# A change to a kernel

A Trainium2 kernel in raw Bass. Each change is traced through the code before it is run; then its result is given, and at the end why.

## The inputs

From the reference program:

~~~python
kernel_name = 'mk_seq_postln_d2_jaxref_r4_e9c903'
~~~

The reference program's inputs, by name, type and shape:

~~~text
L0_attn_x: float32 [8, 512, 256]
L0_attn_Wqkv: float32 [256, 768]
L0_attn_Wproj: float32 [256, 256]
L0_attn_bproj: float32 [256]
L0_attn_alpha: float32 [16]
L0_attn_beta: float32 [16]
L0_attn_gamma: float32 [16]
L0_attn_A: float32 [4, 32, 32]
L0_attn_Wphi1: float32 [4, 32, 16]
L0_attn_bphi1: float32 [4, 16]
L0_attn_Wphi2: float32 [4, 16, 4]
L0_attn_bphi2: float32 [4, 4]
L0_attn_Wpsi1: float32 [4, 32, 32]
L0_attn_bpsi1: float32 [4, 32]
L0_attn_ln_g: float32 [4, 32]
L0_attn_ln_b: float32 [4, 32]
L0_attn_Wpsi2: float32 [4, 32, 4]
L0_attn_bpsi2: float32 [4, 4]
L0_attn_mixing: float32 [4]
L0_attn_temp_scale: float32 []
L0_ffn_slot_query: float32 [1, 16, 256]
L0_ffn_d_Wq: float32 [256, 256]
L0_ffn_d_Wk: float32 [256, 256]
L0_ffn_d_Wv: float32 [256, 256]
L0_ffn_d_Wo: float32 [256, 256]
L0_ffn_d_bq: float32 [256]
L0_ffn_d_bk: float32 [256]
L0_ffn_d_bv: float32 [256]
L0_ffn_d_bo: float32 [256]
L0_ffn_c_Wq: float32 [256, 256]
L0_ffn_c_Wk: float32 [256, 256]
L0_ffn_c_Wv: float32 [256, 256]
L0_ffn_c_Wo: float32 [256, 256]
L0_ffn_c_bq: float32 [256]
L0_ffn_c_bk: float32 [256]
L0_ffn_c_bv: float32 [256]
L0_ffn_c_bo: float32 [256]
L0_ffn_e_ln_g: float32 [16, 256]
L0_ffn_e_ln_b: float32 [16, 256]
L0_ffn_e_W1: float32 [16, 256, 1024]
L0_ffn_e_b1: float32 [16, 1024]
L0_ffn_e_Wg: float32 [16, 256, 1024]
L0_ffn_e_bg: float32 [16, 1024]
L0_ffn_e_W2: float32 [16, 1024, 256]
L0_ffn_e_b2: float32 [16, 256]
L1_attn_Wq: float32 [256, 256]
L1_attn_Wk: float32 [256, 256]
L1_attn_Wv: float32 [256, 256]
L1_attn_Wo: float32 [256, 256]
L1_attn_gn_weight: float32 [256]
L1_attn_gn_bias: float32 [256]
L1_ffn_wqkv: float32 [2, 256, 1536]
L1_ffn_q_scale: float32 [2, 64]
L1_ffn_k_scale: float32 [2, 64]
L1_ffn_wo: float32 [2, 512, 256]
L1_ffn_ln_g: float32 [2, 256]
L1_ffn_ln_b: float32 [2, 256]
L1_ffn_w1: float32 [2, 256, 1364]
L1_ffn_b1: float32 [2, 1364]
L1_ffn_w2: float32 [2, 682, 256]
L1_ffn_b2: float32 [2, 256]
~~~

## The kernel

This version passes the check below. Parts that the changes do not touch are left out, as marked.

~~~python
import concourse.bass as bass
from concourse import mybir
from contextlib import ExitStack
F32 = mybir.dt.float32
BF16 = mybir.dt.bfloat16
ACT = mybir.ActivationFunctionType
ALU = mybir.AluOpType
AX = mybir.AxisListType
P = 128
SEQS, TOKENS, CH = 8, 512, 256
TILES = TOKENS // P
CHUNKS = CH // P
EPS = 1e-5
def split(ap, *sizes):
    names = "abcd"[:len(sizes)]
    return ap.rearrange(f"p ({' '.join(names)}) -> p {' '.join(names)}", **dict(zip(names, sizes)))
def spread(ap, shape):
    while len(ap.shape) < len(shape):
        ap = ap.unsqueeze(len(ap.shape))
    return ap.to_broadcast(list(shape))
def repeated(ap, count):
    return ap.unsqueeze(1).to_broadcast([ap.shape[0], count] + list(ap.shape[1:]))
# ... lines 23 to 25 left out
    def wait_ge(self, sem, value):
        if isinstance(sem, str):
            value += self.continues.get(sem, ("", 0))[1] if value else 0
            sem = self.s[sem]
        if value > self.seen.get(id(sem), 0):
            self.seen[id(sem)] = value
            self.e.wait_ge(sem, value)
class Chain:
    def __init__(self, sem):
        self.sem, self.n = sem, 0
    def up(self):
        self.n += 1
        return self.sem
class Ring:
    def __init__(self, banks, uses, counts):
        self.banks, self.place, self.uses, self.counts = banks, {u: n for n, u in enumerate(uses)}, uses, counts
    def bank(self, use):
        return self.banks[self.place[use] % len(self.banks)]
    def emptied(self, use):
        n = self.place[use] - len(self.banks)
        if n < 0:
            return None
        kind, unit, index = self.uses[n]
        name, per, first, step = self.counts[kind]
        return name, unit * per + index // step + first
class Columns:
    def __init__(self, arena, at, end):
        self.arena, self.at, self.end = arena, at, end
    def take(self, n):
        at = self.at
        self.at += -(-n // 16) * 16
        assert self.at <= self.end, (self.at, self.end)
        return self.arena[:, at:at + n]
UNITS, UNIT, HALF, HD1, H1 = 32, 4, 8, 16, 16
STACK, ROWS = 96, 8
LAG = 2
def tasks1():
    at = {(u, t): [] for u in range(-LAG, UNITS) for t in range(TILES)}
# ... lines 64 to 89 left out
    for n, step in enumerate(((3, 0), (3, 2), (3, 3))):
# ... lines 91 to 94 left out
MISC = ("qk", "v", "shift", "gate", "slot", "proj", "turn0", "turn1")
class Block1:
# ... lines 97 to 100 left out
    def layout1(self):
# ... lines 102 to 107 left out
        self.ex = [split(r.take(UNIT * TOKENS), UNIT, TOKENS) for _ in range(3)]
        values.append(r.take(TILES * H1 * 32))
        self.values = [split(v, TILES, H1, 32) for v in values]
        self.stack = [r.take(2 * UNIT * TOKENS // 2) for _ in range(4)]
# ... lines 112 to 124 left out
        r.at = here
        g = r.take(16 + 9 * P)
        self.wqk = split(r.take(1024), CHUNKS, H1, 2 * HD1)
# ... lines 128 to 134 stand in the diff
        self.stacks_dram = nc.dram_tensor("stacks", (2 * SEQS, 2, STACK, HALF * TOKENS), BF16).ap()
        self.shift_dram = nc.dram_tensor("shifts", (UNITS, ROWS * UNIT, TOKENS), BF16).ap()
        self.dens_dram = nc.dram_tensor("dens", (SEQS, 2, UNIT, 4 * TOKENS), F32).ap()
        self.at1 = tasks1()
        uses = [x for x in EARLY1 if x[0] in MISC]
        for u in range(-LAG, UNITS):
            for t in range(TILES):
# ... lines 142 to 155 stand in the diff
            self.tensor1_task(e, w, *task)
        before = None
        for u, t in self.steps1():
            for j in range(UNIT):
                n = u + LAG
                if n < UNITS:
                    k = (n * TILES + t) * UNIT + j
                    stack = split(self.stack[n % 4].bitcast(BF16), 2, UNIT, TOKENS)
                    w.wait_ge("a_fetch%d" % (n % 4), 32 * (n // 4 + 1))
                    if k >= 3:
                        w.wait_ge("a_m", k - 2)
                    e.matmul(self.psum[:, k % 3], stack[0:STACK, 0, j, t * P:(t + 1) * P], stack[0:STACK, 1, j, :],
                             start=True, stop=True).then_inc(s["a_max"], 1)
                if u >= 0:
# ... lines 170 to 178 stand in the diff
            before = (u, t) if u >= 0 else None
            if t == 1 and 0 <= u + 1 < UNITS:
# ... lines 181 to 184 left out
        for kind, unit, index in TAIL:
# ... lines 186 to 189 left out
    def tensor1_values(self, e, w, u, t):
        s, b, g, k = self.s, u // 4, u % 4, u * TILES + t
        ex, v, bank = self.ex[k % 3], self.values[b % 2], self.psum[:, 5 + u % 2]
        w.wait_ge("a_e", 4 * k + 4)
        w.wait_ge("a_vr", 4 * b + 4)
        if t == 0 and u >= 2:
            w.wait_ge("a_out", u - 1)
        for j in range(UNIT):
            i = e.matmul(bank[32 * j:32 * j + 32, :], v[:, t, 4 * g + j, :], ex[:, j], start=t == 0, stop=t == TILES - 1, skip_group_check=True)
        i.then_inc(s["a_av"], 1)
    def tensor1_task(self, e, w, kind, unit, index):
# ... lines 201 to 208 stand in the diff
            w.wait_ge(("s_blk", "s_met", "s_con")[emptied[1]], 1)
        elif emptied:
            w.wait_ge(*emptied)
# ... lines 212 to 259 left out
    def tensor1_gate(self, e, w, k, bank):
        s, S = self.s, self.S
# ... lines 262 to 284 left out
        elif k == 8:
            terms, place = split(psi2, 4, 4, SEQS), split(S("spread16"), 4, P)
# ... lines 287 to 289 left out
    def scalar1(self, e, w):
        s = self.s
        for task in EARLY1:
            self.scalar1_task(e, w, *task)
        for u, t in self.steps1():
            if u >= 0:
                ex = self.ex[(u * TILES + t) % 3]
                for j in range(UNIT):
                    k = (u * TILES + t) * UNIT + j
# ... lines 299 to 305 stand in the diff
                if n >= 2:
                    w.wait_ge("a_sho%d" % (n % 2), 16 * (n // 2))
                e.activation(self.rows16[n % 2][0:ROWS * UNIT], self.psum[0:ROWS * UNIT, 7], ACT.Copy).then_inc(s["a_rows"], 1)
            for task in self.at1[u, t]:
                self.scalar1_task(e, w, *task)
        for kind, unit, index in TAIL:
            if kind == "s":
                self.scalar2_slot(e, w, unit)
# ... lines 314 to 320 stand in the diff
            if n >= 6:
# ... lines 322 to 325 left out
            if index == 0:
                w.wait_ge("a_setup", 1)
                e.activation(whole, bank, ACT.Copy, scale=self.alpha[:, unit % 2:unit % 2 + 1]).then_inc(s["a_whole"], 1)
            else:
                e.activation(whole, bank, ACT.Copy).then_inc(s["a_whole"], 1)
        elif kind == "v":
# ... lines 332 to 335 left out
            e.activation(self.values[unit % 2][:, index, :, 0:HD1], split(bank[:, 0:CH], H1, HD1), ACT.Copy).then_inc(s["a_vr"], 1)
# ... lines 337 to 364 left out
        s, S = self.s, self.S
        own = self.own1 = Chain(s["a_dve"])
# ... lines 367 to 369 left out
        for task in EARLY1[:2]:
            self.vector1_task(e, w, *task)
        self.vector1_setup(e, w)
        for task in EARLY1[2:]:
            self.vector1_task(e, w, *task)
        before = None
# ... lines 376 to 382 left out
                    e.tensor_reduce(mx[:, t, j:j + 1], self.psum[:, k % 3], AX.X, ALU.max, negate=True).then_inc(s["a_m"], 1)
# ... lines 384 to 391 left out
        for kind, unit, index in TAIL:
# ... lines 393 to 397 left out
        s, S, own = self.s, self.S, self.own1
# ... lines 399 to 413 left out
    def vector1_aside(self, e, w, u):
# ... lines 415 to 418 left out
        e.tensor_copy(self.sums[b % 2][:, g * TOKENS:(g + 1) * TOKENS], self.psum[:, 5 + u % 2]).then_inc(s["a_out"], 1)
    def vector1_shift(self, e, w, n):
        s, own, g = self.s, self.own1, n % 4
        mx, rest = (split(self.maxima[n % 2][:, at:at + 16], TILES, UNIT) for at in (0, 16))
        out = self.shift16[g]
        w.wait_ge("a_m", 16 * (n + 1))
        e.tensor_tensor(mx, mx, repeated(self.S("a_beta")[:, 4 * g:4 * g + 4], TILES), ALU.subtract).then_inc(own.up(), 1)
# ... lines 426 to 430 left out
        e.tensor_tensor(rest, mx, out[:, :, 0], ALU.subtract).then_inc(own.up(), 1)
# ... lines 432 to 438 stand in the diff
            w.wait_ge("a_den_l", 16 * (unit + 1))
            e.reciprocal(self.few, self.few).then_inc(s["a_inv"], 1)
        elif kind == "scale":
# ... lines 442 to 489 left out
        s, S, own, gated = self.s, self.S, self.own1, self.s["a_gated"]
# ... lines 491 to 520 left out
    def gpsimd1(self, e, w):
        s = self.s
        own = self.ownp1 = Chain(s["a_pool"])
# ... lines 524 to 528 left out
        for n in range(4):
            stack = self.stack[n]
            w.wait_ge("a_made_p", 6 + 2 * n)
            e.memset(stack[STACK:P, 0:UNIT * TOKENS // 2], 0.0).then_inc(s["a_made_p"], 1)
            w.wait_ge("a_made_p", 7 + 2 * n)
            e.tensor_copy(split(stack.bitcast(BF16), 2, UNIT * TOKENS)[STACK:P, 1],
                          self.S("ones5")[STACK:P].to_broadcast([P - STACK, UNIT * TOKENS])).then_inc(s["a_made_p"], 1)
        w.wait_ge("a_made_p", 14)
        for task in EARLY1:
            self.gpsimd1_task(e, w, *task)
# ... lines 539 to 549 stand in the diff
            self.cut1(e, w, own, s["a_cutp"], unit, index)
        elif kind == "v" and index == 0:
            w.wait_ge("n%d" % unit, 16)
            w.wait_ge("l_small", 16)
            e.tensor_tensor(self.x_nat[:, unit], self.x_nat[:, unit], repeated(self.S("a_bproj"), TILES), ALU.add).then_inc(s["a_bias"], 1)
        elif kind == "gather":
            rows = self.sums[unit % 2][HD1:P:32]
            w.wait_ge("a_out", 4 * unit + 4)
            w.wait_ge("a_gated", 15)
            if unit:
                w.wait_ge("a_inv_s", 16 * unit)
                w.wait_ge("a_scale", 4 * unit)
            e.dma_start(self.dens_dram[unit, 0], rows).then_inc(s["a_den_s"], 16)
            w.wait_ge("a_den_s", 16 * (unit + 1))
            e.dma_start(self.few, self.dens_dram[unit, 0].rearrange("j t -> (j t)").rearrange("(p n) -> p n", p=P)).then_inc(s["a_den_l"], 16)
        elif kind == "inverse":
            w.wait_ge("a_inv", unit + 1)
            e.dma_start(self.dens_dram[unit, 1].rearrange("j t -> (j t)").rearrange("(p n) -> p n", p=P), self.few).then_inc(s["a_inv_s"], 16)
            w.wait_ge("a_inv_s", 16 * (unit + 1))
            for j in range(4):
                e.dma_start(self.dens[32 * j:32 * j + 32], self.dens_dram[unit, 1, j:j + 1].to_broadcast([32, 4 * TOKENS])).then_inc(s["a_inv_l"], 16)
        elif kind == "norm":
            w.wait_ge("a_stat", unit + 1)
            self.rsqrt(e, w, self.norm1[unit % 2], s["a_rstd"])
# ... lines 574 to 615 left out
        s, (half, g2) = self.s, divmod(u, 2)
# ... lines 617 to 638 left out
        for at, src in runs:
            e.dma_start(to[at:at + src.shape[1]].rearrange("n q t -> q n t"), src).then_inc(s["a_st%d" % index], 16)
H2, SLOTS2, EXPERTS, HIDDEN = 16, 16, 16, 1024
# ... lines 642 to 650 stand in the diff
            "k_mm", "k_kv", "c_kb", "c_vb", "c_vo", "c_cp", "c_sc", "c_sub", "c_exp", "c_rden", "c_mul", "c_turn", "c_aT", "c_av", "c_x"]
    SEMS += ["l_e%d" % n for n in range(RING2)]
    CONTINUES = {"c_stat": ("a_stat", 8), "c_rstd": ("a_rstd", 8), "c_norm": ("a_rows", 32), "c_put0": ("a_put0", 8), "c_put1": ("a_put1", 8),
                 "c_xT0": ("a_whole", 32), "c_xT1": ("a_xTa", 8)}
    def layout2(self):
        r = Columns(self.arena, self.R, self.R + 11296)
        self.work2 = [r.take(2 * TOKENS + 16) for _ in range(2)]
        self.aT2 = [split(r.take(TILES * 2 * P), TILES, 2, P) for _ in range(2)]
# ... lines 659 to 671 stand in the diff
        r = Columns(self.arena, gathered, wide)
        self.e_bias = [r.take(HIDDEN) for _ in range(2)]
        self.u2, self.g2 = r.take(HIDDEN), r.take(HIDDEN)
        r = Columns(self.arena, gathered, wide)
        self.vblk = [split(r.take(256), CHUNKS, P) for _ in range(SEQS)]
        self.hid2 = Columns(self.arena, wide, wide + HIDDEN).take(HIDDEN)
# ... lines 678 to 683 stand in the diff
        self.p2 = [split(r.take(1024), TILES, CHUNKS, P) for _ in range(2)]
        self.norm2 = [r.take(64) for _ in range(2)]
    def query(self, b):
        return self.xT[:, b - 1, :, 1:] if b else self.first_query
    def tensor2_slot(self, e, w, n):
        s, ps, a, b, c = self.s, self.psum, n, n - 1, n - 2
        if n == 0:
# ... lines 691 to 696 stand in the diff
                w.wait_ge("a_xTd", a + 1)
                if a:
# ... lines 699 to 702 left out
            if 0 <= b < SEQS:
# ... lines 704 to 706 left out
                else:
                    w.wait_ge("a_e", 512)
                for k in range(TILES):
                    i = e.transpose(ps[:, 2 + t, k * P:(k + 1) * P], split(self.work2[b % 2][:, 0:1024], 2, TOKENS)[:, t, k * P:(k + 1) * P], self.ident)
                i.then_inc(s["s_turn"], 1)
        if c >= 0:
# ... lines 713 to 720 left out
            i.then_inc(s["s_take"], 1)
    def tensor2_queries(self, e, w, units):
        for unit in units:
            b, f = QUERIES[unit]
            w.wait_ge("l_cw", 64)
            w.wait_ge("q_x", unit)
            for c in range(CHUNKS):
                i = e.matmul(self.psum[:, 7], self.W2["c_Wq"][:, c, f * P:(f + 1) * P], self.xT[:, b, c, 1:], start=c == 0, stop=c == 1)
            i.then_inc(self.s["q_mm"], 1)
    def tensor2(self, e, w):
# ... lines 731 to 763 stand in the diff
        w.wait_ge("l_eb", 32)
        for q in range(4):
# ... lines 766 to 811 left out
        for n in range(SEQS + 4):
# ... lines 813 to 837 left out
            if 0 <= c < SEQS:
                w.wait_ge("c_aT", 2 * c + 2)
                w.wait_ge("c_cp", c + 1)
                for pair in range(2):
                    if c:
                        w.wait_ge("c_x", 2 * (c - 1) + pair + 1)
# ... lines 844 to 847 left out
            if 0 <= d < SEQS:
                w.wait_ge("c_norm", d + 1)
                for k in range(CHUNKS):
                    bank = self.bank2(w, "turn%d" % k, d)
                    for t in range(TILES):
                        i = e.transpose(bank[:, t * P:(t + 1) * P], self.x_nat[:, d, t, k * P:(k + 1) * P], self.ident)
                    i.then_inc(s["c_put%d" % k], 1)
# ... lines 855 to 861 stand in the diff
        place = uses.index((kind, unit))
        if place >= 2:
            kind, unit = uses[place - 2]
            w.wait_ge(*{"vo": ("c_cp", unit + 1), "pT0": ("c_aT", 2 * unit + 1), "pT1": ("c_aT", 2 * unit + 2), "turn0": ("c_xT0", unit + 1), "turn1": ("c_xT1", unit + 1)}[kind])
        return self.psum[:, 4 + place % 2]
    @property
    def uses2(self):
        uses = []
# ... lines 870 to 872 left out
    def scalar2_slot(self, e, w, n):
        s, ps, a, b = self.s, self.psum, n, n - 1
        for t in range(2):
            if a < SEQS:
                work = split(self.work2[a % 2][:, 0:1024], 2, TOKENS)
                st = self.work2[a % 2][:, 1024:]
                w.wait_ge("s_neg", 2 * a + t + 1)
                e.activation(work[:, t], work[:, t], ACT.Exp, bias=st[:, t:t + 1], accum_out=st[:, 4 + t:5 + t]).then_inc(s["s_exp"], 1)
            if 0 <= b < SEQS:
                w.wait_ge("s_turn", 2 * b + t + 1)
                if b >= 2:
                    w.wait_ge("s_take", b - 1)
                e.activation(self.aT2[b % 2][:, :, t], split(ps[:, 2 + t], TILES, P), ACT.Copy).then_inc(s["s_aT"], 1)
    def scalar2_queries(self, e, w, units):
        for unit in units:
            b, f = QUERIES[unit]
            w.wait_ge("q_mm", unit + 1)
# ... lines 890 to 896 stand in the diff
                if q:
                    w.wait_ge("x_turn", 2 * q)
                for n in range(2):
                    w.wait_ge("x_up", 4 * q + 2 * which + n + 1)
                    e.activation(out[:, n * 512:(n + 1) * 512], ps[:, 2 * which + n], ACT.Silu).then_inc(s["x_act"], 1)
                self.scalar2_queries(e, w, self.queries_in(q, which))
            for n in range(2):
# ... lines 904 to 906 left out
                e.activation(hidT[:, 4 * n:4 * n + 4], split(ps[:, 4 + n], 4, P), ACT.Copy).then_inc(s["x_hidT"], 1)
# ... lines 908 to 942 left out
    def vector2_slot(self, e, w, n):
        s, ps, a, c = self.s, self.psum, n, n - 2
# ... lines 945 to 947 left out
        if a < SEQS:
            work = split(self.work2[a % 2][:, 0:1024], 2, TOKENS)
            st = self.work2[a % 2][:, 1024:]
            for t in range(2):
# ... lines 952 to 956 left out
                e.tensor_reduce(st[:, t:t + 1], work[:, t], AX.X, ALU.max, negate=True).then_inc(s["s_neg"], 1)
        if c >= 0:
            g_view = split(self.gathered, CHUNKS, H2, SEQS, SLOTS2)
            w.wait_ge("s_take", c + 1)
# ... lines 961 to 963 left out
        if a < SEQS:
            own = self.own1
            for t in range(2):
                w.wait_ge("s_exp", 2 * a + t + 1)
                e.reciprocal(st[:, 8 + t:9 + t], st[:, 4 + t:5 + t]).then_inc(own.up(), 1)
                w.wait_ge(own.sem, own.n)
                e.tensor_scalar(work[:, t], work[:, t], st[:, 8 + t:9 + t], None, ALU.mult).then_inc(s["s_norm"], 1)
# ... lines 971 to 1003 stand in the diff
            w.wait_ge("x_down", 2 * q + 1)
            e.tensor_copy(tmp, ps[:, 6, 0:256]).then_inc(s["x_back"], 1)
# ... lines 1006 to 1017 left out
        for n, (bias, scale) in enumerate((("c_bk", 0.25), ("c_bv", 1.0))):
# ... lines 1019 to 1027 left out
        for n in range(SEQS + 2):
# ... lines 1029 to 1035 left out
            if a < SEQS:
# ... lines 1037 to 1043 left out
                e.tensor_tensor(x.rearrange("p (g r s) -> p r g s", r=4, s=SLOTS2), scores, spread(split(mx, 4, 16), [P, 4, 16, SLOTS2]), ALU.subtract).then_inc(s["c_sub"], 1)
            if 0 <= c < SEQS:
                for pair in range(2):
                    y = self.x_nat[:, c, 2 * pair:2 * pair + 2]
                    w.wait_ge("c_av", 2 * c + pair + 1)
                    w.wait_ge("s_bias", c + 1)
                    e.tensor_tensor(y, y, split(ps[:, 6 + pair], 2, 256), ALU.add).then_inc(s["c_x"], 1)
                if c >= 2:
# ... lines 1052 to 1069 stand in the diff
            if n < SEQS:
                x = split(self.s2[n % 3][:, 0:1024], 64, SLOTS2)
                w.wait_ge("c_rden", n + 1)
                e.tensor_tensor(x, x, spread(self.s2[n % 3][:, 1152:1216], [P, 64, SLOTS2]), ALU.mult).then_inc(s["c_mul"], 1)
# ... lines 1074 to 1089 left out
    def sync2(self, e, w):
        s = self.s
# ... lines 1092 to 1105 stand in the diff
        for n, name in enumerate(("e_b1", "e_bg")):
            e.dma_start(self.e_bias[n][0:EXPERTS], self.dram[name]).then_inc(s["l_eb"], 16)
# ... lines 1108 to 1114 left out
    def expert2(self, e, o):
        m, x = ORDER2[o]
        e.dma_start(self.ring2[o % RING2], self.dram[m][x]).then_inc(self.s["l_e%d" % (o % RING2)], 16)
H3, HD3 = 8, 32
SLOTS3 = SEQS + 3
class Block3:
# ... lines 1121 to 1128 left out
    def layout3(self):
# ... lines 1130 to 1142 left out
        uses = []
# ... lines 1144 to 1187 left out
    def bank3(self, w, kind, unit, index):
        emptied = self.ring3.emptied((kind, unit, index))
# ... lines 1190 to 1195 left out
        bank = self.bank3(w, kind, b, g)
# ... lines 1197 to 1201 left out
        bank = self.bank3(w, "nat", b, pair)
# ... lines 1203 to 1209 left out
        bank = self.bank3(w, "kt", b, g)
# ... lines 1211 to 1217 left out
        bank = self.bank3(w, "st", b, g)
# ... lines 1219 to 1238 left out
        qk, vn, a, s3, bank = self.qk3[b % 2], self.vn3[b % 2], self.a3[g], self.state3[g], self.psum[:, 6 + g]
# ... lines 1240 to 1257 left out
        bank = self.bank3(w, "stat", b, g)
# ... lines 1259 to 1262 left out
        bank = self.bank3(w, "wo", b, pair)
# ... lines 1264 to 1320 left out
                e.tensor_tensor(x, x, split(self.psum[:, self.ring3.bank(("wo", c, pair))], 2, CH), ALU.add).then_inc(self.s["r_x"], 1)
# ... lines 1322 to 1339 left out
        e.tensor_tensor(self.state3[g], split(self.psum[:, self.ring3.bank(("st", b, g)), 0:3 * P], 3, P), repeated(self.S("same_head32"), 3), ALU.mult).then_inc(self.s["r_mask"], 1)
# ... lines 1341 to 1346 left out
    def vector3_sums(self, e, w, b, g):
        own, st = self.own1, self.st3[g]
# ... lines 1349 to 1354 left out
    def vector3_mean(self, e, w, b, g):
        own, st = self.own1, self.st3[g]
# ... lines 1357 to 1362 left out
    def vector3_normed(self, e, w, b, g):
        own, st, S = self.own1, self.st3[g], self.S
# ... lines 1365 to 1387 left out
        own, s3 = self.ownp1, self.state3[g]
# ... lines 1389 to 1392 left out
    def gpsimd3_rsqrt(self, e, w, b, g):
        own, st = self.ownp1, self.st3[g]
# ... lines 1395 to 1421 left out
    for since, kind, index in PARTS_MLP[(slot - MLP_FIRST) % MLP_STEP][part - 1]:
# ... lines 1423 to 1430 left out
class Block4:
    SEMS = ["m_shifted", "l_wqk4", "l_wv4", "l_wo4", "l_w1", "l_w2", "l_rot", "t_qa", "t_rn", "m_hTa", "m_gelu", "m_half", "m_hp", "m_gate", "m_lin", "m_w2", "t_o"]
    CONTINUES = {
        "t_qk": ("x_up", 16), "t_v": ("x_turn", 8), "t_turn": ("s_turn", 16), "t_sc": ("s_sc", 16), "t_pT": ("c_turn", 16), "t_av": ("c_av", 16), "t_wo": ("q_mm", 16),
        "m_back0": ("s_take", 8), "m_back1": ("c_sc", 8),
        "t_qp": ("c_exp", 8), "t_sq": ("s_exp", 16), "t_vn": ("a_vr", 48), "t_pTa": ("c_aT", 16), "t_oa": ("c_cp", 8), "t_exp": ("x_act", 16), "m_yTa": ("x_hidT", 8),
        "t_pna": ("s_aT", 16),
        "t_kT": ("x_mul", 4), "t_ss": ("x_back", 4), "t_rot": ("h_v", 5), "t_max": ("c_rden", 8), "t_neg": ("c_sub", 8), "t_pn": ("c_x", 16),
        "t_rden": ("a_xTd", 8), "t_pTd": ("s_add", 16), "t_x": ("a_x", 48), "t_norm": ("s_norm", 16), "m_stat": ("a_stat", 24), "m_norm": ("a_norm", 16),
        "m_hTd": ("s_neg", 16), "m_hid": ("k_kv", 2), "m_xw": ("s_gath", 8), "m_yTd": ("x_out", 5), "f_add": ("a_m", 544), "f_stat": ("a_prep", 32),
        "f_norm": ("a_out", 48), "m_rstd": ("a_rstd", 24), "m_bias": ("c_mul", 8), "f_rstd": ("s_bias", 8), "t_rotary": ("a_cutp", 44)}
    def layout4(self):
        top = Columns(self.arena, self.END - 10240, self.END)
        self.wqkv4, self.wo4 = split(top.take(3072), CHUNKS, 3, H4 * HD4), split(top.take(1024), PAIRS, CH)
        self.w1, self.w2 = split(top.take(3072), CHUNKS, 2, HID_TILES, P), split(top.take(1792), HID_TILES + 1, CH)
        small = Columns(self.arena, self.small_from, self.small_from + 3152)
# ... lines 1447 to 1458 left out
        self.hT = split(r.take(1024), CHUNKS, TOKENS)
        self.hidden = [r.take(512) for _ in range(HID_TILES - 1)] + [r.take(256)]
        self.kept_dram = self.nc.dram_tensor("kept_x", (SEQS, P, TILES * CH), F32).ap()
        uses = []
# ... lines 1463 to 1475 left out
    def emptied4(self, w, kind, m, index):
        place = self.ring4.place[kind, m, index] - 4
        if place < 0:
            return
        kind, m, index = self.ring4.uses[place]
# ... lines 1481 to 1542 left out
        bank = self.bank4("qk"[side], i, 0)
# ... lines 1544 to 1552 left out
    def tensor4_scores(self, e, w, i):
# ... lines 1554 to 1556 left out
        for group in range(2):
            for hh in range(2):
                self.emptied4(w, "s", i, 2 * group + hh)
            for pair in (2 * group, 2 * group + 1):
                for half in range(2):
                    at, end = (64 * half if t else P), 3 * 64 + 64 * half
# ... lines 1563 to 1570 left out
        bank = split(self.bank4("w", i, pair), 2, 2, P)
# ... lines 1572 to 1581 left out
    def tensor4_attend(self, e, w, i):
        first = i % TILES == 0
# ... lines 1584 to 1619 left out
    def tensor4_mlp(self, e, w, slot, part):
        s = self.s
        for m, kind, index in mlp_pieces(slot, part):
# ... lines 1623 to 1625 left out
            if kind == "down":
# ... lines 1627 to 1631 left out
                for k in range(HID_TILES):
                    last = k == HID_TILES - 1
# ... lines 1634 to 1690 left out
        at, pr, rden = 0 if i % TILES else P, split(self.probs[i % 2][:, 0:2048], H4, 2 * P), self.probs[i % 2][:, 2064:2072]
# ... lines 1692 to 1713 left out
        at = 0 if i % TILES else P
# ... lines 1715 to 1722 left out
        at = 0 if i % TILES else 1
# ... lines 1724 to 1728 left out
        s, S = self.s, self.S
        for m, kind, index in mlp_pieces(slot, part):
# ... lines 1731 to 1784 left out
        at = 0 if i % TILES else P
# ... lines 1786 to 1795 left out
        at, rn = 0 if i % TILES else P, self.work4[i % 2][:, 2064:2072]
# ... lines 1797 to 1811 left out
        e.scalar_tensor_tensor(mx[:, q4], mx[:, q4], -1.0, rn[:, q4], ALU.mult, ALU.mult).then_inc(self.s["t_neg"], 1)
# ... lines 1813 to 1837 left out
        for half in range(2):
# ... lines 1839 to 1849 left out
        at = 0 if i % TILES else 1
# ... lines 1851 to 1855 left out
        s, S, own = self.s, self.S, self.own1
# ... lines 1857 to 1865 left out
        for m, kind, index in mlp_pieces(slot, part):
# ... lines 1867 to 1901 left out
        s, own, b, some = self.s, self.own1, m % SEQS, slice(2 * pair, 2 * pair + 2)
        x, small = self.x_nat[:, b, some], self.norm4[1]
# ... lines 1904 to 1920 left out
        s, own = self.s, self.ownp1
# ... lines 1922 to 1943 left out
        for at, scales in ((0, rot[:, 1024:1152]), (512, rot[:, 1152:1280])):
# ... lines 1945 to 2031 left out
class Program(Block1, Block2, Block3, Block4):
    SEMS = ["l_keep", "l_small", "l_late", "l_wqkv", "l_wproj", "l_wqk", "edge"] + [n % b for n in ("x%d", "n%d") for b in range(SEQS)]
    COLUMNS = 206 * 256 + 448
    def __init__(self, nc, dram, small_at, out):
        self.nc, self.dram, self.small_at, self.out = nc, dram, small_at, out
    def build(self):
# ... lines 2038 to 2041 left out
        with ExitStack() as ctx:
            self.s = {n: ctx.enter_context(nc.semaphore(n)) for names in (Program.SEMS, *(block.SEMS for block in blocks)) for n in names}
            self.s.update({n: self.s[earlier] for n, (earlier, _) in continues.items()})
            self.arena = ctx.enter_context(nc.sbuf_tensor("arena", [P, self.COLUMNS], F32))
            self.psum = ctx.enter_context(nc.psum_tensor("banks", [P, 8, 512], F32))
# ... lines 2047 to 2054 left out
    def layout(self):
        r = Columns(self.arena, 0, self.COLUMNS)
# ... lines 2057 to 2063 stand in the diff
        self.ident = self.S("identity")
        self.R, self.END = r.at, self.COLUMNS
# ... lines 2066 to 2069 left out
    def S(self, name):
        group, at, n = self.small_at[name]
        return self.pieces[group][:, at:at + n]
# ... lines 2073 to 2109 left out
        stats, mv, own = split(small[:, 0:24], TILES, 6), split(small[:, 24:32], TILES, 2), self.own1
# ... lines 2111 to 2118 left out
        own, mv = self.ownp1, split(small[:, 24:32], TILES, 2)
# ... lines 2120 to 2130 left out
def _padded(w, shape):
    import numpy as np
    out = np.zeros(shape, w.dtype)
    out[tuple(slice(0, n) for n in w.shape)] = w
    return out
def _constants():
# ... lines 2137 to 2156 left out
    half = np.arange(0, 64, 2, dtype=f4)
# ... lines 2158 to 2170 left out
    big = f4(-3.0e38)
    out["window_mask"] = np.concatenate([np.where(i > j, big, f4(0)), np.where(i < j, big, f4(0))], 1).astype(f4)
    return out
def _layouts(inp):
    import numpy as np
    I = {k: np.asarray(v) for k, v in inp.items()}
    A = {k[8:]: v for k, v in I.items() if k.startswith("L0_attn_")}
    D = {k[7:]: v for k, v in I.items() if k.startswith("L0_ffn_")}
# ... lines 2179 to 2184 left out
    big, small = {}, {}
    big["x"] = A["x"]
    big["xT"] = A["x"].reshape(8, 512, 2, 128).transpose(3, 0, 2, 1).reshape(128, -1)
    W = A["Wqkv"]
# ... lines 2189 to 2209 left out
    small["a_lng"] = A["ln_g"].reshape(128, 1)
    small["a_lnb"] = A["ln_b"].reshape(128, 1)
    small["a_psi2"] = block_diag(A["Wpsi2"], 32, 4)
# ... lines 2213 to 2224 stand in the diff
    small["e_lng"] = np.tile(D["e_ln_g"], (8, 1))
    small["e_lnb"] = np.tile(D["e_ln_b"], (8, 1))
    big["e_b1"] = D["e_b1"].reshape(16, 1024)
# ... lines 2228 to 2230 left out
        big[n] = np.stack([_chunked(w) for w in D[n]])
# ... lines 2232 to 2257 left out
        (big if n in ("decay_q", "decay_k") else small)[n] = a
    at, groups = {}, {}
# ... lines 2260 to 2263 left out
        at[n] = (group, sum(q.shape[1] for q in parts), a.shape[1])
        parts.append(a)
    for group, parts in groups.items():
        big[group] = np.concatenate(parts, 1)
    return {n: np.ascontiguousarray(a, np.float32) for n, a in big.items()}, at
def kernel(**inputs):
# ... lines 2270 to 2273 left out
    dram = {n: nc.dram_tensor(f"in_{n}", a.shape, mybir.dt.float32, kind="ExternalInput").ap() for n, a in arrays.items()}
# ... lines 2275 to 2278 left out
~~~

## The check

Each version is built for the chip and then run in the instruction-level simulator with its race detector on. The run must end, and the outputs must be finite and agree with the reference within bounds. A version can fail by a data race, a semaphore race, a deadlock, NaN or inf, wrong values, a read of memory that it has not written, or a refusal by the build. The simulator fills memory that was never written with NaN and refuses most reads of bytes that still belong to an earlier tile.

## Change 1, to the kernel above

~~~diff
--- before.py
+++ after.py
@@ -128,7 +128,8 @@
         self.g_mean = split(g[:, 0:16], CHUNKS, SEQS)
         self.g_flat = g[:, 0:16]
         self.g_area = [g[:, 16 + i * P:16 + (i + 1) * P] for i in range(9)]
-        self.meet, self.const = split(r.take(512), CHUNKS, 256), r.take(16)[:, 0:2]
+        assert r.at <= self.END - 512
+        self.meet = split(self.arena[:, self.END - 512:self.END], CHUNKS, 256)
         once = self.sums[1]
         self.slot_w = [split(once[:, at:at + 512], CHUNKS, CH) for at in (0, 512)]
         self.q_blk, self.q_T = split(once[:, 1024:1536], CHUNKS, 16, 16), split(once[:, 1536:1568], CHUNKS, 16)
@@ -142,14 +143,21 @@
                 if t == 1 and 0 <= u + 1 < UNITS:
                     uses.append(("shift", u + 1, 0))
                 uses += [x for x in self.at1[u, t] if x[0] in MISC]
-        uses += [x for x in TAIL if x[0] in MISC]
+        tail = [x for x in TAIL if x[0] in MISC]
         self.misc = Ring([7], uses, {
             "qk": ("a_whole", 2, 1, 1), "v": ("a_vr", 4, 1, 1), "shift": ("a_rows", 1, 1, 1), "gate": ("a_gated", 0, 1, 1), "slot": ("slot", 0, 0, 1),
             "proj": ("a_x", 4, 1, 1), "turn0": ("a_xTd", 1, 1, 1), "turn1": ("a_xTa", 1, 1, 1)})
+        self.misc_tail = Ring([7, 6], tail, self.misc.counts)
+        self.misc_last = uses[-1]
     def steps1(self):
         for u in range(-LAG, UNITS):
             for t in range(TILES):
                 yield u, t
+    def bank1(self, use):
+        return self.psum[:, self.misc_tail.bank(use) if use in self.misc_tail.place else self.misc.bank(use)]
+    def exp_bank1(self, k):
+        late = (UNITS - LAG) * TILES * UNIT
+        return 3 + k % 2 if k < late else (3, 4, 0, 1, 2)[(k - late) % 5]
     def tensor1(self, e, w):
         s = self.s
         for task in EARLY1:
@@ -170,9 +178,14 @@
                     k = (u * TILES + t) * UNIT + j
                     stack = split(self.stack[u % 4].bitcast(BF16), 2, UNIT, TOKENS)
                     w.wait_ge("a_shl%d" % (u % 4), 16 * (u // 4 + 1))
-                    if k >= 2:
+                    late = k - (UNITS - LAG) * TILES * UNIT
+                    if late >= 5:
+                        w.wait_ge("a_e", k - 4)
+                    elif late >= 2:
+                        w.wait_ge("a_m", 4 * TILES * UNITS)
+                    elif k >= 2:
                         w.wait_ge("a_e", k - 1)
-                    e.matmul(self.psum[:, 3 + k % 2], stack[:, 1, j, t * P:(t + 1) * P], stack[:, 0, j, :],
+                    e.matmul(self.psum[:, self.exp_bank1(k)], stack[:, 1, j, t * P:(t + 1) * P], stack[:, 0, j, :],
                              start=True, stop=True).then_inc(s["a_exp"], 1)
                 if j == 1 and before is not None:
                     self.tensor1_values(e, w, *before)
@@ -201,8 +214,18 @@
         s = self.s
         if kind not in MISC:
             return
-        bank = self.psum[:, 7]
-        emptied = self.misc.emptied((kind, unit, index))
+        use = (kind, unit, index)
+        bank = self.bank1(use)
+        if use in self.misc_tail.place:
+            emptied = self.misc_tail.emptied(use)
+            if self.misc_tail.place[use] == 0:
+                last, unit_before, index_before = self.misc_last
+                name, per, first, step = self.misc.counts[last]
+                emptied = name, unit_before * per + index_before // step + first
+            elif self.misc_tail.place[use] == 1:
+                emptied = "a_out", UNITS
+        else:
+            emptied = self.misc.emptied(use)
         if emptied and emptied[0] == "a_gated":
             w.wait_ge("a_gated", GATE_OUT[emptied[1] - 1])
         elif emptied and emptied[0] == "slot":
@@ -299,7 +322,7 @@
                     w.wait_ge("a_exp", k + 1)
                     if u * TILES + t >= 3:
                         w.wait_ge("a_av", u * TILES + t - 2)
-                    e.activation(ex[:, j], self.psum[:, 3 + k % 2], ACT.Exp).then_inc(s["a_e"], 1)
+                    e.activation(ex[:, j], self.psum[:, self.exp_bank1(k)], ACT.Exp).then_inc(s["a_e"], 1)
             if t == 1 and 0 <= u + 1 < UNITS:
                 n = u + 1
                 w.wait_ge("a_shift", n + 1)
@@ -314,7 +337,7 @@
             else:
                 self.scalar1_task(e, w, kind, unit, index)
     def scalar1_task(self, e, w, kind, unit, index):
-        s, S, bank = self.s, self.S, self.psum[:, 7]
+        s, S, bank = self.s, self.S, self.bank1((kind, unit, index)) if kind in MISC else None
         if kind == "qk":
             n = 2 * unit + index
             w.wait_ge("a_qk", n + 1)
@@ -432,7 +455,7 @@
         w.wait_ge(own.sem, own.n)
         e.tensor_copy(out[:, :, 1], rest).then_inc(s["a_prep"], 1)
     def vector1_task(self, e, w, kind, unit, index):
-        s, own, bank = self.s, self.own1, self.psum[:, 7]
+        s, own, bank = self.s, self.own1, self.bank1((kind, unit, index)) if kind in MISC else None
         if kind == "qk" and unit < 2:
             self.cut1(e, w, own, s["a_cutv"], unit, index)
         elif kind == "inverse":
@@ -539,11 +562,8 @@
         for u, t in self.steps1():
             for task in self.at1[u, t]:
                 self.gpsimd1_task(e, w, *task)
-        for kind, unit, index in TAIL:
-            if kind == "s":
-                self.gpsimd2_slot(e, w, unit)
-            else:
-                self.gpsimd1_task(e, w, kind, unit, index)
+        for task in TAIL:
+            self.gpsimd1_task(e, w, *task)
     def gpsimd1_task(self, e, w, kind, unit, index):
         s, own = self.s, self.ownp1
         if kind == "qk" and unit >= 2:
@@ -642,9 +662,10 @@
 RING2, EARLY2 = 10, 6
 ORDER2 = [(m, 4 * q + j) for q in range(4) for m in ("e_W1", "e_Wg", "e_W2") for j in range(4)]
 QUERIES = [(b, f) for b in range(SEQS) for f in range(CHUNKS)]
-TAIL = [("apply", 6, 0), ("gather", 7, 0), ("turn0", 6, 0), ("turn1", 6, 0), ("s", 0, 0), ("s", 1, 0), ("inverse", 7, 0), ("s", 2, 0), ("scale", 7, 0), ("scale", 7, 1),
-        ("proj", 7, 0), ("proj", 7, 1), ("s", 3, 0), ("proj", 7, 2), ("proj", 7, 3), ("norm", 7, 0), ("s", 4, 0), ("apply", 7, 0), ("s", 5, 0), ("turn0", 7, 0), ("turn1", 7, 0),
+TAIL = [("gather", 7, 0), ("apply", 6, 0), ("s", 0, 0), ("turn0", 6, 0), ("turn1", 6, 0), ("s", 1, 0), ("inverse", 7, 0), ("s", 2, 0), ("s", 3, 0), ("scale", 7, 0), ("scale", 7, 1),
+        ("proj", 7, 0), ("proj", 7, 1), ("proj", 7, 2), ("proj", 7, 3), ("norm", 7, 0), ("s", 4, 0), ("apply", 7, 0), ("s", 5, 0), ("turn0", 7, 0), ("turn1", 7, 0),
         ("s", 6, 0), ("s", 7, 0), ("s", 8, 0), ("s", 9, 0)]
+FIRST_QUERIES = 4
 class Block2:
     SEMS = ["l_slot", "l_dw", "l_cw", "l_eb", "s_mm", "s_blk", "s_met", "s_con", "s_sc", "s_turn", "s_take", "s_add", "s_neg", "s_norm", "s_gath", "s_exp", "s_aT", "s_bias",
             "h_mm", "h_v", "h_p", "h_hT", "h_zero", "q_mm", "q_x", "x_up", "x_act", "x_turn", "x_hidT", "x_down", "x_back", "x_mul", "x_out",
@@ -659,13 +680,17 @@
         gathered = r.at
         self.gathered = r.take(CHUNKS * H2 * P)
         wide = r.at
-        self.W2 = {n: split(r.take(512), CHUNKS, CH) for n in ("d_Wv", "d_Wo", "c_Wq", "c_Wk", "c_Wv", "c_Wo")}
+        wv, self.wo_d = r.take(512), [split(r.take(512), 2, CH)]
+        self.wv_d = self.arena[:, wide:wide + 512 + HD1]
+        self.W2 = {n: split(r.take(512), CHUNKS, CH) for n in ("c_Wq", "c_Wk", "c_Wv", "c_Wo")}
+        self.W2["d_Wv"] = split(wv, CHUNKS, CH)
         self.ring2_at = r.at
         r = Columns(self.arena, self.R, gathered)
         self.padded = r.take(CHUNKS * EXPERTS * 32)
         self.first_query = split(r.take(1024), CHUNKS, TOKENS)
         slots = r.take(256 * 4 + 32)
         self.o2, self.h2, self.tmp2 = (slots[:, n * 256:(n + 1) * 256] for n in range(3))
+        self.headsT = split(slots[:, 256:768], 4, P)
         self.oT, self.st2 = split(slots[:, 768:1024], CHUNKS, P), slots[:, 1024:]
         self.kvT = split(r.take(512), 2, CHUNKS, P)
         self.chosen = split(r.take(512), EXPERTS, 32)
@@ -678,6 +703,8 @@
         r = Columns(self.arena, self.ring2_at, self.ring2_at + RING2 * 2048)
         self.ring2 = [r.take(2048) for _ in range(RING2)]
         r = Columns(self.arena, self.R + 22336, r.at)
+        assert r.end + 512 <= self.END - 512
+        self.wo_d.append(split(self.arena[:, r.end:r.end + 512], 2, CH))
         self.kblk = split(r.take(512), CHUNKS, SEQS, 32)
         self.vo = [split(r.take(512), CHUNKS, CH) for _ in range(3)]
         self.s2 = [r.take(1024 + 192) for _ in range(3)]
@@ -691,6 +718,7 @@
             w.wait_ge("a_m", 512)
             w.wait_ge("s_met", 1)
             w.wait_ge("s_con", 1)
+            w.wait_ge("a_e", 4 * TILES * UNITS)
         for t in range(2):
             if a < SEQS:
                 w.wait_ge("a_xTa", a + 1)
@@ -731,33 +759,29 @@
         s, ps, W = self.s, self.psum, self.W2
         g3 = split(self.gathered, CHUNKS, H2, P)
         w.wait_ge("s_gath", SEQS)
-        w.wait_ge("l_dw", 32)
+        w.wait_ge("l_dw", 48)
         w.wait_ge("a_out", 32)
-        for hd in range(H2):
+        for g in range(4):
             for c in range(CHUNKS):
-                i = e.matmul(ps[:, 6, hd * 16:hd * 16 + 16], g3[:, c, hd], W["d_Wv"][:, c, hd * 16:hd * 16 + 16], start=c == 0, stop=c == 1)
+                for j in range(4):
+                    at = c * CH + (4 * g + j) * 16
+                    i = e.matmul(ps[32 * j:32 * j + 32, 6, g * P:(g + 1) * P], self.wv_d[:, at:at + 32], g3[:, c, 4 * g + j], start=c == 0, stop=c == 1, skip_group_check=True)
         i.then_inc(s["h_mm"], 1)
         self.tensor2_queries(e, w, (0,))
         w.wait_ge("h_v", 1)
-        for c in range(CHUNKS):
-            i = e.transpose(ps[:, 3, c * P:(c + 1) * P], self.tmp2[:, c * P:(c + 1) * P], self.ident)
+        for g in range(4):
+            i = e.matmul(ps[:, 0, 0:256], self.headsT[:, g], self.wo_d[g // 2][:, g % 2], start=g == 0, stop=g == 3)
         i.then_inc(s["h_mm"], 1)
-        self.tensor2_queries(e, w, (1,))
-        w.wait_ge("h_v", 2)
-        for c in range(CHUNKS):
-            i = e.matmul(ps[:, 0, 0:256], self.oT[:, c], W["d_Wo"][:, c], start=c == 0, stop=c == 1)
-        i.then_inc(s["h_mm"], 1)
-        self.tensor2_queries(e, w, (2,))
+        self.tensor2_queries(e, w, (1, 2))
         w.wait_ge("h_v", 3)
-        for c in range(CHUNKS):
-            i = e.transpose(ps[:, 1, c * P:(c + 1) * P], self.o2[:, c * P:(c + 1) * P], self.ident)
-        i.then_inc(s["h_mm"], 1)
-        self.tensor2_queries(e, w, (3, 4))
-        w.wait_ge("h_v", 5)
         for c in range(CHUNKS):
             i = e.transpose(ps[:, 2, c * P:(c + 1) * P], self.h2[:, c * P:(c + 1) * P], self.ident)
         i.then_inc(s["h_mm"], 1)
-        self.tensor2_queries(e, w, (5,))
+        w.wait_ge("h_v", 2)
+        for c in range(CHUNKS):
+            i = e.transpose(ps[:, 5, c * P:(c + 1) * P], self.o2[:, c * P:(c + 1) * P], self.ident)
+        i.then_inc(s["h_mm"], 1)
+        self.tensor2_queries(e, w, (3,))
         hT = split(self.padded, CHUNKS, EXPERTS, 32)
         hidT = split(self.hid2, 8, P)
         w.wait_ge("h_hT", 1)
@@ -855,7 +879,7 @@
             if n == SEQS + 1:
                 self.tensor3_slot(e, w, 0)
     def queries_in(self, q, place):
-        unit = 6 + 4 * q + place
+        unit = FIRST_QUERIES + 4 * q + place
         return (unit,) if unit < len(QUERIES) else ()
     def bank2(self, w, kind, unit):
         uses = self.uses2
@@ -890,7 +914,7 @@
             e.activation(self.query(b)[:, f], self.psum[:, 7], ACT.Identity, bias=self.S("c_bq")[:, f:f + 1]).then_inc(self.s["q_x"], 1)
     def scalar2(self, e, w):
         s, ps = self.s, self.psum
-        self.scalar2_queries(e, w, range(6))
+        self.scalar2_queries(e, w, range(FIRST_QUERIES))
         hidT = split(self.hid2, 8, P)
         for q in range(4):
             for which, out in enumerate((self.u2, self.g2)):
@@ -971,33 +995,32 @@
     def vector2(self, e, w):
         s, S, ps, own = self.s, self.S, self.psum, self.own1
         o, h, tmp, st = self.o2, self.h2, self.tmp2, self.st2
+        w.wait_ge("s_turn", 2 * SEQS)
+        e.tensor_tensor(o, S("d_bo"), S("slot"), ALU.add).then_inc(own.up(), 1)
         w.wait_ge("h_mm", 1)
-        e.tensor_tensor(tmp, ps[:, 6, 0:256], S("d_bv"), ALU.add).then_inc(s["h_v"], 1)
+        e.tensor_tensor(self.headsT, split(ps[:, 6], 4, P), spread(S("d_bv"), [P, 4, P]), ALU.add).then_inc(s["h_v"], 1)
         e.tensor_copy(self.chosen[0:EXPERTS], spread(self.ident[0:EXPERTS, 0:EXPERTS], [EXPERTS, EXPERTS, 32])).then_inc(own.up(), 1)
         w.wait_ge("h_mm", 2)
-        e.tensor_copy(self.oT, split(ps[:, 3, 0:256], CHUNKS, P)).then_inc(s["h_v"], 1)
+        w.wait_ge(own.sem, own.n)
+        e.tensor_tensor(o, o, ps[:, 0, 0:256], ALU.add).then_inc(s["h_v"], 1)
+        w.wait_ge("h_v", 2)
+        e.bn_stats(st[:, 0:6], o).then_inc(own.up(), 1)
+        w.wait_ge(own.sem, own.n)
+        e.bn_aggr(st[:, 6:8], st[:, 0:6]).then_inc(s["h_p"], 1)
+        w.wait_ge("h_p", 1)
+        e.scalar_tensor_tensor(h, o, st[:, 6:7], S("e_lng"), ALU.subtract, ALU.mult).then_inc(own.up(), 1)
+        w.wait_ge("h_p", 3)
+        w.wait_ge(own.sem, own.n)
+        e.scalar_tensor_tensor(h, h, st[:, 8:9], S("e_lnb"), ALU.mult, ALU.add).then_inc(s["h_v"], 1)
+        hT = split(self.padded, CHUNKS, EXPERTS, 32)
         w.wait_ge("h_mm", 3)
-        e.tensor_tensor(o, ps[:, 0, 0:256], S("d_bo"), ALU.add).then_inc(own.up(), 1)
-        w.wait_ge(own.sem, own.n)
-        e.tensor_tensor(o, o, S("slot"), ALU.add).then_inc(s["h_v"], 1)
-        w.wait_ge("h_v", 3)
-        e.bn_stats(st[:, 0:6], o).then_inc(own.up(), 1)
-        w.wait_ge(own.sem, own.n)
-        e.bn_aggr(st[:, 6:8], st[:, 0:6]).then_inc(s["h_p"], 1)
-        w.wait_ge("h_mm", 4)
-        e.tensor_copy(self.oT, split(ps[:, 1, 0:256], CHUNKS, P)).then_inc(s["h_v"], 1)
-        w.wait_ge("h_p", 3)
-        e.tensor_scalar(h, o, st[:, 6:7], st[:, 8:9], ALU.subtract, ALU.mult).then_inc(own.up(), 1)
-        w.wait_ge(own.sem, own.n)
-        e.tensor_tensor(h, h, S("e_lng"), ALU.mult).then_inc(own.up(), 1)
-        w.wait_ge(own.sem, own.n)
-        e.tensor_tensor(h, h, S("e_lnb"), ALU.add).then_inc(s["h_v"], 1)
-        hT = split(self.padded, CHUNKS, EXPERTS, 32)
-        w.wait_ge("h_mm", 5)
         w.wait_ge("h_zero", 1)
         for c in range(CHUNKS):
             i = e.tensor_copy(hT[:, c, :, 0:SEQS].rearrange("p e b -> p b e"), split(ps[:, 2, c * P:(c + 1) * P], SEQS, EXPERTS))
         i.then_inc(s["h_hT"], 1)
+        w.wait_ge("h_mm", 4)
+        e.tensor_copy(self.oT, split(ps[:, 5, 0:256], CHUNKS, P)).then_inc(s["h_v"], 1)
+        w.wait_ge("h_v", 4)
         for q in range(4):
             w.wait_ge("x_act", 4 * q + 4)
             e.tensor_tensor(self.u2, self.u2, self.g2, ALU.mult).then_inc(s["x_mul"], 1)
@@ -1052,18 +1075,16 @@
                     w.wait_ge("c_norm", c - 1)
                 self.stats_of(e, w, "c_x", [2 * c + 1, 2 * c + 1, 2 * c + 2, 2 * c + 2], self.norm2[c % 2], self.x_nat[:, c], s["c_stat"])
         self.vector3_slot(e, w, 0)
-    def gpsimd2_slot(self, e, w, n):
-        c = n - 2
-        if c >= 0:
-            w.wait_ge("s_take", c + 1)
-            e.tensor_tensor(self.x_nat[:, c], self.x_nat[:, c], repeated(self.S("c_bo"), TILES), ALU.add).then_inc(self.s["s_bias"], 1)
     def gpsimd2(self, e, w):
         s, st, own = self.s, self.st2, self.ownp1
+        w.wait_ge("s_take", SEQS)
         e.memset(self.padded, 0.0).then_inc(s["h_zero"], 1)
         w.wait_ge("h_p", 1)
         e.tensor_scalar(st[:, 9:10], st[:, 7:8], EPS, None, ALU.add).then_inc(s["h_p"], 1)
         w.wait_ge("h_p", 2)
         e.tensor_tensor(st[:, 8:9], st[:, 9:10], self.half[:, 0:1], ALU.pow).then_inc(s["h_p"], 1)
+        for b in range(SEQS):
+            e.tensor_tensor(self.x_nat[:, b], self.x_nat[:, b], repeated(self.S("c_bo"), TILES), ALU.add).then_inc(s["s_bias"], 1)
         for b in range(SEQS):
             self.gpsimd2_values(e, w, b)
         for n in range(SEQS + 2):
@@ -1092,14 +1113,16 @@
         w.wait_ge("a_av", 4 * UNITS)
         w.wait_ge("a_st0", 48 * 16)
         w.wait_ge("a_st1", 48 * 16)
-        for n in ("d_Wv", "d_Wo"):
-            e.dma_start(self.W2[n], split(self.dram[n], CHUNKS, CH)).then_inc(s["l_dw"], 16)
+        wo = split(self.dram["d_Wo"], 4, CH)
+        e.dma_start(self.W2["d_Wv"], split(self.dram["d_Wv"], CHUNKS, CH)).then_inc(s["l_dw"], 16)
+        e.dma_start(self.wo_d[0], wo[:, 0:2]).then_inc(s["l_dw"], 16)
         for n in ("c_Wq", "c_Wk", "c_Wv", "c_Wo"):
             e.dma_start(self.W2[n], split(self.dram[n], CHUNKS, CH)).then_inc(s["l_cw"], 16)
         for o in range(EARLY2):
             self.expert2(e, o)
         w.wait_ge("a_xTd", SEQS)
         w.wait_ge("a_xTa", SEQS)
+        e.dma_start(self.wo_d[1], wo[:, 2:4]).then_inc(s["l_dw"], 16)
         for o in range(EARLY2, RING2):
             self.expert2(e, o)
         w.wait_ge("h_mm", 1)
@@ -2057,7 +2080,7 @@
         self.x_nat = split(r.take(SEQS * TILES * CH), SEQS, TILES, CH)
         self.xT = split(r.take(SEQS * CHUNKS * (TOKENS + 1)), SEQS, CHUNKS, TOKENS + 1)
         self.pieces = {"keep": r.take(self.dram["keep"].shape[-1])}
-        self.half, self.ident16 = r.take(64), r.take(64).bitcast(BF16)
+        self.half, self.const, self.ident16 = r.take(48), r.take(16)[:, 0:2], r.take(64).bitcast(BF16)
         self.small_from = r.at
         self.pieces["small"] = r.take(self.dram["small"].shape[-1])
         self.pieces["late"] = r.take(self.dram["late"].shape[-1])
@@ -2213,12 +2236,14 @@
     small["a_bpsi2"] = rows(A["bpsi2"].reshape(16, 1))
     small["a_mix"] = rows(np.repeat(A["mixing"], 4).reshape(16, 1))
     small["a_temp"] = rows(np.broadcast_to(A["temp_scale"], (16, 1)))
-    for n in ("d_Wq", "d_Wv", "d_Wo", "c_Wq", "c_Wk", "c_Wv", "c_Wo"):
+    for n in ("d_Wq", "d_Wv", "c_Wq", "c_Wk", "c_Wv", "c_Wo"):
         big[n] = _chunked(D[n])
     big["d_WkT"] = _chunked(D["d_Wk"].T)
+    big["d_Wo"] = _padded(D["d_Wo"].reshape(4, 4, 16, 256), (4, 4, 32, 256)).transpose(1, 2, 0, 3).reshape(128, -1)
+    small["d_bv"] = _padded(D["d_bv"].reshape(4, 4, 16), (4, 4, 32)).transpose(1, 2, 0).reshape(128, 4)
     for n in ("d_bq", "d_bk", "c_bq", "c_bk", "c_bv"):
         small[n] = col2(D[n])
-    for n in ("d_bv", "d_bo", "c_bo"):
+    for n in ("d_bo", "c_bo"):
         small[n] = bc(D[n])
     small["slot"] = np.tile(D["slot_query"][0], (8, 1))
     small["slotT"] = _chunked(D["slot_query"][0].T)
~~~

### Trace

**Step 1. The hunks in order.**
- layout1: `meet` moves to the last 512 columns of the arena, and `const` leaves this layout.
- Ring hunk: `misc` stays on bank 7. `misc_tail` uses banks 7 and 6. `bank1` and `exp_bank1` are new.
- tensor1: late exp scores use banks 3, 4, 0, 1, 2, with new waits on `a_e` and `a_m`.
- tensor1_task: emptied rules for the tail ring.
- scalar1, scalar1_task and vector1_task: banks come from the same helpers.
- gpsimd1: `gpsimd2_slot` is no longer called. TAIL is reordered, and `FIRST_QUERIES = 4`.
- layout2: `wv_d`, `wo_d` in two halves, `headsT` over `slots[:, 256:768]`.
- tensor2_slot: a wait for `a_e` 512.
- tensor2: transposed heads in bank 6, output in bank 0, transposes in banks 2 and 5; `h_mm` and `h_v` are renumbered.
- queries_in and scalar2: 6 becomes `FIRST_QUERIES`.
- vector2: a new head with fewer steps.
- gpsimd2: waits `s_take` 8 and does the eight `s_bias` adds.
- sync2: three `l_dw` loads.
- layout: `half` takes 48 columns and `const` takes 16.
- _layouts: padded `d_Wo` and `d_bv`.

**Step 2. Exp banks.** `late` starts at k = 30·16 = 480. Late 0 and 1 use banks 3 and 4 under `a_e` ≥ k-1, so the use two back is read. Late 2, 3 and 4 use banks 0, 1 and 2 after `a_m` ≥ 4·4·32 = 512. The last maximum matmul is issued at u = 29, so this wait can be met. Late 5 (k = 485) takes bank 3 again after `a_e` ≥ 481, which covers exp 480. Late 31 (k = 511) takes bank (3,4,0,1,2)[1] = 4, last used by late 26 (k = 506), and waits `a_e` ≥ 507. The rotation holds. The slots reuse banks 0 to 4 only after `a_e` 512.

**Step 3. Tail ring.** The MISC uses are turn0 6 (bank 7), turn1 6 (bank 6), proj 7,0 to 7,3 (7, 6, 7, 6), turn0 7 (7), turn1 7 (6). Place 0 waits for the last use of `misc`. Place 1 waits `a_out` 32, and unit 31 was in bank 5 + 31 % 2 = 6. Place 2 waits for `a_xTd` 7 and place 3 for `a_xTa` 7, by the count formula. Writers and readers all ask `bank1`. The bank of the take matmul is in left-out lines, so its relation to bank 6 is not settled here.

**Step 4. Does `wv_d` read past the weights?** The largest `at` is 256 + 15·16 = 496, so the slice covers 496 to 527. `wv` ends at 512, and the next `take(512)` is `wo_d[0]`, not `c_Wq`. Both loads and `wo_d[1]` increment `l_dw`, and tensor2 waits `l_dw` 48, so all three have landed. The sixteen extra columns are finite. Their products reach rows 16 to 31 of each 32-partition group, and `_padded(D["d_Wo"]...)` is zero there. The operand is 32 columns wide and its output starts at 32j, as the Trainium skill's TensorE page asks of a column tile.

Each j has its own quadrant and each g its own columns of bank 6. For one g the pairs c = 0 (start) and c = 1 finish before the next g starts. Clearing the written-bits of finished groups loses no data.

**Step 5. Overlays in R.** `work2` fills 0 to 2080, `aT2[0]` 2080 to 3104, `aT2[1]` 3104 to 4128. `o2` is 2048 to 2304, over the tail of `work2[1]` and over `aT2[0]`. The vector engine writes it after `s_turn` 16, and its last slot has already waited `s_take` 8. Both earlier users are finished. `headsT` is 2304 to 2816, over `h2` and `tmp2`. `h` is written only after `h_mm` 2, whose matmuls have read `headsT`. That overlay is ordered too.

**Step 6. Pool engine.** Removing the slots removes their `s_take` waits, but `w.wait_ge("s_take", SEQS)` now stands before the memset of `padded`. The tail's tensor reads of `x_nat` precede `s_take` 8 on that engine. The eight adds still bring `s_bias` to 8, which agrees with `"f_rstd": ("s_bias", 8)`.

**Step 7. Queries.** Units 0, then 1 and 2, then 3 are issued in tensor2, and `queries_in` continues at 4 + 4q + place. Q = 0 covers 4 to 7 for places 0 to 3, and q = 2 ends at 15. The total stays 16, as `"t_wo": ("q_mm", 16)` needs.

**Step 8. Counts of the renumbered semaphores.** Does `h_v` still end where a later name expects it? The old vector2 increments it at `tmp`, the first `oT` copy, `o` after the slot add, the second `oT` copy and `h`: five times. The new one increments it at `headsT` (1), `o` (2), `h` (3) and `oT` (4): four times. The local waits 1, 2, 3 and 4 are all met, so block 2 goes on.

Block4 has `"t_rot": ("h_v", 5)`, and the diff does not touch it. `build` makes `t_rot` the same semaphore object, and `wait_ge` does `value += self.continues.get(sem, ("", 0))[1] if value else 0`. The constant equals the five old printed increments exactly, so in the passing code no left-out line adds one before block 4. No hunk adds one either.

**Step 9. Follow it into block 4.** Before the first rotation completes, the semaphore is at 4. A wait for `t_rot` 1 becomes `h_v` ≥ 5, but the first increment brings 5 only if the base is 5 less one. Counting it out: base 4 plus one increment gives 5, while the wait for 1 asks 1 + 5 = 6.

Every wait therefore needs one more rotation than its own. With N increments in block 4 the semaphore ends at 4 + N, and a wait for the last rotation asks 5 + N. The consumers' lines are left out, but each rotated tile has to be awaited by its readers, the last included. Earlier waits may also block if rotation n+1 needs a buffer that the reader of rotation n frees. Either way the wait is never satisfied.

**Step 10. Remaining counts.** `h_mm` drops from 5 to 4 and appears in no printed CONTINUES entry. Block 3's table is left out. `h_p` stays at 3.

**Step 11. Forecast.** No certain race or wrong value was found in the printed lines before block 4. The `h_v` base of 5 against an actual 4 leaves the rotation waits one short on every schedule. The engines should stop in block 4 and the run should not end.

Verdict before the run: it deadlocks (chance of passing: 4 in 100).

### Result

The version deadlocked.

~~~text
DeadlockException: Deadlock detected!
simulate(): machine quiescent with 40 timeline(s) still parked — deadlock:
  core 0 I-15168: parked on SemWait { wait: SyncWait { sync_type: semaphore, id: 197, ant_name: Some("x_up"), wait_mode: sem_ge_imm, wait_value: Some(20), wait_reg: None }, receive_overhead_ns: 8 }
  core 0 I-20226: parked on SemWait { wait: SyncWait { sync_type: semaphore, id: 239, ant_name: Some("t_qa"), wait_mode: sem_ge_imm, wait_value: Some(2), wait_reg: None }, receive_overhead_ns: 11 }
  core 0 I-24717: parked on SemWait { wait: SyncWait { sync_type: semaphore, id: 191, ant_name: Some("h_v"), wait_mode: sem_ge_imm, wait_value: Some(7), wait_reg: None }, receive_overhead_ns: 35 }
[cut]
~~~

## Trying a fix

Steps 8 and 9 found this fault. The parked wait `h_v` ≥ 7 is `t_rot` 2 plus the untouched base 5, whereas block 2 now leaves four increments. The other printed waits, `x_up` 20 and `t_qa` 2, are likely downstream; the message is cut.

~~~diff
--- before.py
+++ after.py
@@ -1459,5 +1459,5 @@
         "t_qp": ("c_exp", 8), "t_sq": ("s_exp", 16), "t_vn": ("a_vr", 48), "t_pTa": ("c_aT", 16), "t_oa": ("c_cp", 8), "t_exp": ("x_act", 16), "m_yTa": ("x_hidT", 8),
         "t_pna": ("s_aT", 16),
-        "t_kT": ("x_mul", 4), "t_ss": ("x_back", 4), "t_rot": ("h_v", 5), "t_max": ("c_rden", 8), "t_neg": ("c_sub", 8), "t_pn": ("c_x", 16),
+        "t_kT": ("x_mul", 4), "t_ss": ("x_back", 4), "t_rot": ("h_v", 4), "t_max": ("c_rden", 8), "t_neg": ("c_sub", 8), "t_pn": ("c_x", 16),
         "t_rden": ("a_xTd", 8), "t_pTd": ("s_add", 16), "t_x": ("a_x", 48), "t_norm": ("s_norm", 16), "m_stat": ("a_stat", 24), "m_norm": ("a_norm", 16),
         "m_hTd": ("s_neg", 16), "m_hid": ("k_kv", 2), "m_xw": ("s_gath", 8), "m_yTd": ("x_out", 5), "f_add": ("a_m", 544), "f_stat": ("a_prep", 32),
~~~

With base 4 the wait for `t_rot` 2 asks `h_v` ≥ 6, which the second rotation supplies, and every later rotation wait falls by the same one. The run reached block 4 before stopping, so blocks 1 to 3 raised no race up to there. No column moves. What remains is a wrong value or a later race that the deadlock hid, notably around the padded head weights; both were traced as sound, so a pass is likely. Chance of passing: 90 in 100.

The patched version passed the check.

The pass confirms that base 4 is the missing repair under this check; the patched version was not run on a chip. It cures the fault: `t_rot` waits now count exactly what they name, with no order added and none of the change given up. The bank 6 heads, the wider `wv_d` slice and the tail ring passed together, none tested alone. That the other parked waits lay downstream was a guess at left-out lines. The printed code shows no other place to mend.

## Why change 1 failed

The rule comes from the code. `wait_ge` adds a continued name's fixed base, so that base must equal the increments made before the name takes over. The earlier kernel was protected because its `vector2` raised `h_v` five times, matching the 5 in `CONTINUES`. The waits carry their values as immediates, so the failing version would hang on a chip too; it was not run there.

The trace in hindsight. The forecast of a deadlock was right. Step 8 decided it with its count of increments against the base, and step 9 carried this into block 4. One sentence of step 9 is false: "A wait for `t_rot` 1 becomes `h_v` ≥ 5". With the base of 5 it becomes `h_v` ≥ 6, as the same step then counts out, and the forecast rests on the 6. Step 9 rested on left-out consumer lines for where the stop falls; it allowed both a stall at the last rotation and an earlier one. The value in the message points to the early stall. Step 3 left the bank of the take matmul open. The patched version differs from the failing one by the one constant, so its pass supports steps 2 to 7 and settles that doubt only as far as the simulator's check goes. The trace named no second fault, and the run showed none.

To carry over. When a change adds or removes increments on a semaphore that a later block continues under another name, recount its total and compare it with the base in the `CONTINUES` table, even if the diff leaves that table alone.
